# A change to a kernel

A Trainium2 kernel in raw Bass. Each change is traced through the code before it is run; then its result is given, and at the end why.

## The inputs

From the reference program:

~~~python
kernel_name = 'mk_prb_d1_jaxref_r8_260678'
_drawn_inputs = setup_inputs
def setup_inputs(seed: int=0):
    np.random.seed(seed)
    _w = jnp.asarray
    def _L0_attn_setup():
        import jax, jax.numpy as jnp
        import numpy as np
        DIM = 128
        HEADS = 16
        DIM_HEAD = 64
        SOFTCLAMP = 50.0
        def _rmsnorm(x, w):
            eps = jnp.finfo(x.dtype).eps
            var = jnp.mean(jnp.square(x), axis=-1, keepdims=True)
            return x * jax.lax.rsqrt(var + eps) * w
        def _head_rmsnorm(x, gamma):
            norm = jnp.linalg.norm(x, axis=-1, keepdims=True)
            normed = x / jnp.maximum(norm, 1e-12)
            scale = (gamma + 1.0) * DIM_HEAD ** 0.5
            return normed * scale[None, :, None, :]
        key = jax.random.key(seed)
        ks = jax.random.split(key, 7)
        b, n = (4, 256)
        di = HEADS * DIM_HEAD
        s = 0.02
        return {'tokens': jax.random.normal(ks[0], (b, n, DIM), dtype=jnp.float32), 'norm_w': jnp.ones((DIM,), dtype=jnp.float32), 'Wq': jax.random.normal(ks[1], (DIM, di), dtype=jnp.float32) * s, 'Wkv': jax.random.normal(ks[2], (DIM, 2 * di), dtype=jnp.float32) * s, 'Wo': jax.random.normal(ks[3], (di, DIM), dtype=jnp.float32) * s, 'q_gamma': jnp.zeros((HEADS, DIM_HEAD), dtype=jnp.float32), 'k_gamma': jnp.zeros((HEADS, DIM_HEAD), dtype=jnp.float32)}
    _L0_attn_in = _L0_attn_setup()
    def _L0_ffn_setup():
        import jax, jax.numpy as jnp
        import numpy as np
        LORA_DIM = 16
        LORA_TOKEN_INDEX = 1
        B, S, D, H = (4, 256, 128, 512)
        key = jax.random.key(seed)
        ks = jax.random.split(key, 6)
        x = jax.random.normal(ks[0], (B, S, D), dtype=jnp.float32)
        W1 = jax.random.normal(ks[1], (H, D), dtype=jnp.float32) * 0.02
        b1 = jnp.zeros((H,), dtype=jnp.float32)
        W2 = jax.random.normal(ks[2], (D, H), dtype=jnp.float32) * 0.02
        b2 = jnp.zeros((D,), dtype=jnp.float32)
        scale = jnp.asarray(0.001, dtype=jnp.float32)
        return {'x': x, 'W1': W1, 'b1': b1, 'W2': W2, 'b2': b2, 'scale': scale}
    _L0_ffn_in = _L0_ffn_setup()
    _d = {'L0_attn_tokens': _L0_attn_in['tokens'], 'L0_attn_norm_w': _L0_attn_in['norm_w'], 'L0_attn_Wq': _L0_attn_in['Wq'], 'L0_attn_Wkv': _L0_attn_in['Wkv'], 'L0_attn_Wo': _L0_attn_in['Wo'], 'L0_attn_q_gamma': _L0_attn_in['q_gamma'], 'L0_attn_k_gamma': _L0_attn_in['k_gamma'], 'L0_ffn_W1': _L0_ffn_in['W1'], 'L0_ffn_b1': _L0_ffn_in['b1'], 'L0_ffn_W2': _L0_ffn_in['W2'], 'L0_ffn_b2': _L0_ffn_in['b2'], 'L0_ffn_scale': _L0_ffn_in['scale']}
    _x0 = _d['L0_attn_tokens']
    _d['L0_attn_tokens'] = jax.random.normal(jax.random.fold_in(jax.random.key(seed), 1), (32, 256, 128), dtype=_x0.dtype)
    del _x0
    return _d
def setup_inputs(seed=0):
    import zlib
    import numpy as np
    out = dict(_drawn_inputs(seed))
    spreads = {'L0_attn_norm_w': (1.0, 0.6),
     'L0_attn_q_gamma': (0.0, 0.8),
     'L0_attn_k_gamma': (0.0, 0.8),
     'L0_ffn_b1': (0.0, 0.322),
     'L0_ffn_b2': (0.0, 0.1)}
    factors = {'L0_attn_Wq': 3.341, 'L0_attn_Wkv': 2.957, 'L0_attn_Wo': 2.948}
    for name, (base, spread) in spreads.items():
        noise = np.random.default_rng([zlib.crc32(name.encode()), seed]).standard_normal(out[name].shape)
        drawn = base * np.exp(spread * noise) if base else spread * noise
        out[name] = jnp.asarray(drawn.astype(out[name].dtype))
    for name, factor in factors.items():
        out[name] = (out[name] * factor).astype(out[name].dtype)
    return out
~~~

## The kernel

This version passes the check below. Parts that the changes do not touch are left out, as marked.

~~~python
from contextlib import ExitStack
import concourse.bass as bass
from concourse import mybir
F32 = mybir.dt.float32
F32R = mybir.dt.float32r
BF16 = mybir.dt.bfloat16
F16 = mybir.dt.float16
I32 = mybir.dt.int32
ALU = mybir.AluOpType
ACT = mybir.ActivationFunctionType
AX_X = mybir.AxisListType.X
P = 128
HEADS = 16
DH = 64
PAIRS = HEADS // 2
HIDDEN = 512
HC = HIDDEN // P
RANK = 4
BLOCK = 32
ROWS = 2 * BLOCK + 2 * RANK
SOFTCLAMP = 50.0
LN_EPS = 1e-5
RMS_EPS = 2.0 ** -23
NORM2_MIN = 1e-24
RSQRT_SEED = float(0x5F3759DF)
LIFT = 4.1588830833596715
AUX_BANKS = 3
AUX = [
    (1, "k", 0, 1), (1, "k", 1, 1), (1, "q", 2, 1),
    (2, "qkT", 4, 0), (2, "qkT", 5, 0),
    (3, "q", 3, 1), (3, "k", 2, 1),
    (4, "k", 3, 1), (4, "oT", 0, -1),
    (5, "oT", 1, -1), (5, "low", 0, 0),
    (6, "oT", 2, -1), (6, "v", 0, 1),
    (7, "oT", 3, -1), (7, "qkT", 6, 0),
    (8, "qkT", 7, 0), (8, "v", 1, 1),
    (9, "hid", 0, 0), (9, "hid", 1, 0),
    (10, "low", 1, 0),
    (11, "v", 2, 1), (11, "v", 3, 1), (11, "xhT", 0, 2),
    (12, "qkT", 0, 1), (12, "qkT", 1, 1),
    (13, "xnT", 0, 2),
    (14, "q", 0, 2), (14, "q", 1, 2),
    (15, "qkT", 2, 1), (15, "qkT", 3, 1),
]
assert len(AUX) % AUX_BANKS == 0
PER_BATCH = {"xhT": 1, "xnT": 1, "q": 4, "k": 4, "v": 4, "oT": 4, "low": 2, "qkT": 8, "hid": 2}
STAGE = {2: "turn", 1: "front", 0: "attn", -1: "back"}
SCORE_BANKS = 2
RING = 4
VALUES_LAG = 3
VECTOR_STEPS = [
    [("result",), ("sum", 0), ("select_rows",)],
    [("sum", 1), ("divide",), ("splits",)],
    [("splits",), ("select_low",)],
    [("divide",), ("splits",), ("sum", 2), ("norm_stats",)],
    [("sum", 3), ("sum", 4), ("normalise", 3, 0)],
    [("divide",), ("updates",), ("sum", 5)],
    [("sum", 6), ("splits",), ("sum", 7)],
    [("seed",), ("divide",), ("splits",)],
    [("splits",)],
    [("divide",), ("norm_apply",)],
    [("normalise", 0, 1), ("updates",)],
    [("splits",), ("divide",)],
    [("normalise", 1, 1), ("splits",)],
    [("divide",), ("normalise", 2, 1)],
    [("splits",)],
    [("splits",), ("divide",)],
]
POOL_STEPS = [
    [("lo",)],
    [("lo",)],
    [("lo",), ("square", 0)],
    [("lo",), ("square", 1)],
    [("lo",), ("square", 2)],
    [("lo",), ("square", 3)],
    [("lo",), ("rstd",)],
    [("lo",), ("newton", 0)],
    [("lo",), ("newton", 1)],
    [("lo",), ("newton", 2)],
    [("lo",), ("bias",)],
    [("lo",)],
    [("lo",)],
    [("lo",)],
    [("lo",)],
    [("lo",)],
]
SELECT_SLOT = 3
STORE_SLOT = 12
Y_PRODUCTS = {5: 4, 7: 2, 9: 3, 10: 6, 12: 2, 13: 5, 15: 2}
class Step:
    def __init__(self, half, odd, stages):
        self.half, self.odd, self.stages = half, odd, stages
        self.number = None if not isinstance(half, int) else 2 * half + odd
    def batch(self, ahead):
        m = self.odd + ahead
        return 2 * self.half + m, m % 2, self.half + m // 2
def stages_of(n, batches):
    out = set()
    if 0 <= n < batches:
        out.add("attn")
    if 0 <= n + 1 < batches:
        out.add("front")
    if 0 <= n + 2 < batches:
        out.add("turn")
        if n > -2:
            out.add("norm")
    if 0 <= n + 3 < batches:
        out.add("load")
    if 0 <= n - 1 < batches:
        out.add("back")
    if 0 <= n - 2 < batches:
        out.add("store")
    return out
def block_kernel(nc, tokens, norm_w, wq, wkv, wo, q_gamma, k_gamma, w1, b1, w2, b2, scale, out):
    batches, seq, dim = tokens.shape
    TT = seq // P
    assert dim == P and TT == 2 and wq.shape[1] == HEADS * DH and w1.shape[0] == HIDDEN and batches % 2 == 0
    QK = 2 * HEADS * DH
    QKV = QK + HEADS * DH
    with ExitStack() as ctx:
        def sb(name, shape, dt=F32):
            return ctx.enter_context(nc.sbuf_tensor(name, shape, dt))
        def sem(name):
            return ctx.enter_context(nc.semaphore(name))
        ps_scores = ctx.enter_context(nc.psum_tensor("ps_scores", [P, SCORE_BANKS, 512], F32))
        ps_o = ctx.enter_context(nc.psum_tensor("ps_o", [P, 2, 512], F32))
        ps_aux = ctx.enter_context(nc.psum_tensor("ps_aux", [P, AUX_BANKS, 512], F32))
        ps_y = ctx.enter_context(nc.psum_tensor("ps_y", [P, 512], F32))
        ident = sb("ident", [P, P])
# ... lines 130 to 151 left out
        rstd = sb("rstd", [P, 2, TT])
        xn = sb("xn", [P, 2, TT, P])
        xh = sb("xh", [P, TT, P])
        xnT = sb("xnT", [P, 2, seq])
        xhT_hi = sb("xhT_hi", [P, 2, seq], F32R)
        xhT_lo = sb("xhT_lo", [P, 2, seq], F32R)
        qk = sb("qk", [P, 2, TT, QK])
# ... lines 159 to 163 left out
        sq_k = sb("sq_k", [P, 2, 512])
# ... lines 165 to 167 left out
        rnorm = sb("rnorm", [P, TT * 2 * HEADS])
        newton_a = sb("newton_a", [P, TT * 2 * HEADS])
        newton_b = sb("newton_b", [P, TT * 2 * HEADS])
        heads_T = sb("heads_T", [P, PAIRS, 2, 2, seq], F16)
        v_hi = sb("v_hi", [P, 2, TT, HEADS, DH + 1], BF16)
        v_lo = sb("v_lo", [P, 2, TT, HEADS, DH], BF16)
        clamped = sb("clamped", [P, RING, TT * seq])
# ... lines 175 to 178 left out
        oT = sb("oT", [P, PAIRS, seq])
# ... lines 180 to 185 left out
        hid = sb("hid", [P, 2, HC, seq])
# ... lines 187 to 212 left out
        k_squared = sem("k_squared")
        norm2_made = sem("norm2_made")
        seed_made = sem("seed_made")
        newton_step = sem("newton_step")
        q_scaled = sem("q_scaled")
        qk_normed = sem("qk_normed")
        scores_done = sem("scores_done")
# ... lines 220 to 223 left out
        rden_made = sem("rden_made")
        o_normed = sem("o_normed")
        aux_filled = {k: sem(f"{k}_filled") for k in PER_BATCH}
        xT_hi_made = sem("xT_hi_made")
        xT_split = sem("xT_split")
        xnT_copied = sem("xnT_copied")
        k_copied = sem("k_copied")
        v_hi_made = sem("v_hi_made")
        v_split = sem("v_split")
        qkT_hi_made = sem("qkT_hi_made")
        qkT_split = sem("qkT_split")
        oT_copied = sem("oT_copied")
        sel_copied = sem("sel_copied")
        low_made = sem("low_made")
        weff_made = sem("weff_made")
        gelu_done = sem("gelu_done")
        y_filled = sem("y_filled")
        xb2_made = sem("xb2_made")
        y_added = sem("y_added")
        AUX_READ = {"xhT": (xT_split, 1), "xnT": (xnT_copied, 1), "q": (q_scaled, 1), "k": (k_copied, 1),
                    "v": (v_split, 1), "qkT": (qkT_split, 1),
                    "oT": (oT_copied, 1), "low": (weff_made, 1), "hid": (gelu_done, 2)}
        def wait(eng, s, value):
            if isinstance(value, int) and value <= 0:
                return
            eng.wait_ge(s, value)
# ... lines 250 to 260 left out
        def aux_tasks(st, slot, kinds):
            for i, (s, kind, k, ahead) in enumerate(AUX):
                if s == slot and kind in kinds and STAGE[ahead] in st.stages:
                    yield i, kind, k, ahead
        def head_of(st, slot, lag):
            ahead, head = (0, slot - lag) if slot >= lag else (-1, slot - lag + HEADS)
            there = "attn" if ahead == 0 else "back"
            return (ahead, head) if there in st.stages else None
        def run_all(eng, run):
            for n in range(-2, batches + 2):
                st = Step(n // 2, n % 2, stages_of(n, batches))
                st.before = stages_of(n - 1, batches)
                run(st)
        block = ctx.enter_context(nc.Block())
        @block.sync
        def _(sp):
            def x_of(b):
                return tokens[bass.ds(b, 1)].rearrange("o (t p) d -> p (o t) d", p=P)
# ... lines 279 to 293 left out
            def load_rows(st):
                b, par, _ = st.batch(1)
                normed, used = [v if isinstance(v, int) else sp.to_reg(v) for v in (b + 1, 3 * b)]
                sp.wait_ge(xn_made, normed)
                if isinstance(b, int) and b == 0:
                    sp.wait_ge(rows_cleared, 1)
                wait(sp, sel_copied, used)
                for j in range(2):
                    for at in range(0, ROWS, BLOCK):
                        sp.dma_start(sel_raw[at:at + 2 * RANK, j], xn[1 + j:4 * RANK + j:2, par, 0])\
                            .then_inc(rows_loaded, 16)
            def run(st):
                if "load" in st.stages:
                    b, par, _ = st.batch(3)
                    if not (isinstance(b, int) and b < 2):
                        wait(sp, xn_made, b - 1)
                        sp.dma_start(x_in[:, par], x_of(b)).then_inc(x_loaded[par], 16)
                if "attn" in st.stages:
                    b, par, _ = st.batch(0)
                    wait(sp, xb2_made, b - 1)
                    sp.dma_start(x_res[:, par], x_of(b)).then_inc(res_loaded[par], 16)
                for s in range(HEADS):
                    if "front" in st.stages and s == SELECT_SLOT:
                        load_rows(st)
                    if "store" in st.stages and s == STORE_SLOT:
                        b, par, _ = st.batch(-2)
                        wait(sp, y_added, b + 1)
                        sp.dma_start(out[bass.ds(b, 1)].rearrange("o (t p) d -> p (o t) d", p=P),
                                     y_sb[:, par]).then_inc(y_stored[par], 16)
# ... lines 323 to 326 left out
        def _(pe):
            def mm3(o, hi_l, lo_l, hi_r, lo_r, last=True):
                pe.matmul(o, hi_l, hi_r, start=True, stop=False)
                pe.matmul(o, hi_l, lo_r, start=False, stop=False)
                return pe.matmul(o, lo_l, hi_r, start=False, stop=last)
# ... lines 332 to 338 left out
            def aux(st, i, kind, k, ahead):
                wait_bank(pe, st, i)
                bank = ps_aux[:, i % AUX_BANKS, :]
                b, par, _ = st.batch(ahead)
                done = aux_filled[kind]
                if kind in ("xhT", "xnT"):
                    wait(pe, xn_made, b + 1)
                    for t in range(TT):
                        ins = pe.transpose(bank[:, t * P:(t + 1) * P], xh[:, t] if kind == "xhT" else xn[:, par, t],
                                           ident[:])
                elif kind in ("q", "k"):
                    t, c = k // 2, k % 2 + (0 if kind == "q" else 2)
                    if kind == "q" and k == 0:
                        if isinstance(b, int) and b == 0:
                            pe.wait_ge(w_split, 3)
                        wait(pe, xT_split, b + 1)
                    tok, col = slice(t * P, (t + 1) * P), slice(c * 512, (c + 1) * 512)
                    ins = mm3(bank, xhT_hi[:, par, tok], xhT_lo[:, par, tok], w_hi[:, col], w_lo[:, col])
                elif kind == "v":
                    t, c = k // 2, k % 2
                    tok, col = slice(t * P, (t + 1) * P), slice(QK + c * 512, QK + (c + 1) * 512)
                    ins = mm3(bank, xhT_hi[:, par, tok], xhT_lo[:, par, tok], w_hi[:, col], w_lo[:, col])
                elif kind == "qkT":
                    if k % 2 == 0:
                        wait(pe, qk_normed, 4 * b + k // 2 + 1)
                    for j in range(2):
                        for t in range(TT):
                            at = j * HEADS * DH + k * P
                            ins = pe.transpose(bank[:, (j * TT + t) * P:(j * TT + t + 1) * P],
                                               qk[:, par, t, at:at + P], ident[:])
                elif kind == "oT":
                    wait(pe, o_normed, PAIRS * b + 2 * k + 2)
                    for j in range(2):
                        for t in range(TT):
                            at = (2 * k + j) * P
                            ins = pe.transpose(bank[:, (j * TT + t) * P:(j * TT + t + 1) * P],
                                               o_sb[:, par, t, at:at + P], ident[:])
                elif kind == "low":
                    wait(pe, low_made, 2 * b + k + 1)
                    rows = low1[:].rearrange("p a b -> p (a b)") if k == 0 else low2[:].rearrange("p a b c -> p (a b c)")
                    ins = pe.matmul(bank, sel_rows[:, 1, :], rows, start=True, stop=True)
                elif kind == "hid":
                    if k == 0:
                        wait(pe, weff_made, 2 * b + 1)
                    for j in range(2):
                        ins = pe.matmul(bank[:, j * seq:(j + 1) * seq], w1_eff[:, 2 * k + j], xnT[:, par],
                                        start=True, stop=True)
                ins.then_inc(done, 1)
            def scores(st, pair):
                b, par, _ = st.batch(0)
                wait(pe, qkT_split, PAIRS * b + pair + 1)
                wait(pe, clamp_done, HEADS * b + 2 * pair)
                hi, lo, q, k = 0, 1, 0, 1
                for t in range(TT):
                    keys = slice(t * P, (t + 1) * P)
                    for i, (left, right) in enumerate(((hi, hi), (lo, hi), (hi, lo))):
                        for odd in range(2):
                            rows = slice(DH * odd, DH * odd + DH)
                            ins = pe.matmul(ps_scores[:, odd, t * seq:(t + 1) * seq],
                                            heads_T[rows, pair, left, k, keys], heads_T[rows, pair, right, q],
                                            start=(i == 0), stop=(i == 2))
                            if t == TT - 1 and i == 2:
                                ins.then_inc(scores_done, 1)
            def values(st, ahead, h):
                b, par, _ = st.batch(ahead)
# ... lines 404 to 439 left out
            def run(st):
                if st.number == 0:
                    pe.wait_ge(consts_loaded, 16 * 3)
                for s in range(HEADS):
                    if "attn" in st.stages and s % 2 == 0:
                        scores(st, s // 2)
                    for task in aux_tasks(st, s, PER_BATCH):
                        aux(st, *task)
                    if "back" in st.stages and s in Y_PRODUCTS:
                        result(st, sum(Y_PRODUCTS.get(i, 0) for i in range(s)), Y_PRODUCTS[s])
                    late = head_of(st, s, VALUES_LAG)
                    if late:
                        values(st, *late)
            run_all(pe, run)
        @block.scalar
        def _(act):
            def run(st):
                for s in range(HEADS):
                    if "attn" in st.stages:
                        b, par, _ = st.batch(0)
                        buf = s % RING
                        wait(act, scores_done, HEADS * b + s + 1)
                        wait(act, probs_done, HEADS * b + s + 1 - RING)
                        nc.scalar.activation(clamped[:, buf], ps_scores[:, s % SCORE_BANKS], ACT.Tanh).then_inc(clamp_done, 1)
                    late = head_of(st, s, 1)
                    if late:
                        ahead, h = late
                        b, par, _ = st.batch(ahead)
                        buf = h % RING
                        wait(act, clamp_done, HEADS * b + h + 1)
                        wait(act, attended, HEADS * b + h + 1 - RING)
                        nc.scalar.activation(probs[:, buf], clamped[:, buf], ACT.Exp, bias=LIFT,
                                             scale=SOFTCLAMP * DH ** -0.5).then_inc(probs_done, 1)
                    for i, kind, k, ahead in aux_tasks(st, s, ("xhT", "xnT", "q", "k", "v", "oT", "qkT", "hid")):
                        b, par, _ = st.batch(ahead)
                        bank = ps_aux[:, i % AUX_BANKS, :]
                        act.wait_ge(aux_filled[kind], PER_BATCH[kind] * b + k + 1)
                        if kind == "xhT":
                            nc.scalar.copy(xhT_hi[:, par], bank[:, 0:seq]).then_inc(xT_hi_made, 1)
                        elif kind == "xnT":
                            nc.scalar.copy(xnT[:, par], bank[:, 0:seq]).then_inc(xnT_copied, 1)
                        elif kind == "q":
                            wait(act, norm2_made, 8 * (b - 1) + 4 * (k // 2) + k % 2 + 1)
                            nc.scalar.activation(sq_q[:, k], bank, ACT.Square).then_inc(q_squared, 1)
                        elif kind == "k":
                            if k == 0:
                                wait(act, aux_filled["qkT"], PAIRS * (b - 1))
                            t, c = k // 2, 2 + k % 2
                            nc.scalar.copy(qk[:, par, t, c * 512:(c + 1) * 512], bank).then_inc(k_copied, 1)
                        elif kind == "v":
                            if k == 0:
                                wait(act, attended, HEADS * (b - 1))
                            t, c = k // 2, k % 2
                            nc.scalar.copy(v_hi[:, par, t, 8 * c:8 * c + 8, 0:DH],
                                           bank.rearrange("p (h d) -> p h d", d=DH)).then_inc(v_hi_made, 1)
                        elif kind == "oT":
                            nc.scalar.copy(oT[:, 2 * k:2 * k + 2], bank.rearrange("p (j t) -> p j t", j=2))\
                                .then_inc(oT_copied, 1)
                        elif kind == "qkT":
                            nc.scalar.copy(heads_T[:, k, 0].rearrange("p j t -> p (j t)"), bank)\
                                .then_inc(qkT_hi_made, 1)
                        elif kind == "hid":
                            for j in range(2):
                                c = 2 * k + j
                                nc.scalar.activation(hid[:, par, c], bank[:, j * seq:(j + 1) * seq], ACT.Gelu,
                                                     bias=b1_col[:, c:c + 1]).then_inc(gelu_done, 1)
            for c in range(3):
                part = slice(c * HEADS * DH, (c + 1) * HEADS * DH)
                act.wait_ge(w_scaled, c + 1)
                nc.scalar.copy(w_hi[:, part], w_raw[:, part]).then_inc(w_hi_made, 1)
            act.wait_ge(ffn_turned, 1)
            nc.scalar.copy(b1_col[:], ps_o[:, 0, 0:HC]).then_inc(ffn_copied, 1)
# ... lines 512 to 516 left out
        def _(dve):
            v = nc.vector
            v.memset(v_hi[:, :, :, :, DH:DH + 1], 1.0)
            def norm_stats(st):
                b, par, half = st.batch(2)
                dve.wait_ge(x_loaded[par], 16 * (half + 1))
                for t in range(TT):
                    v.bn_stats(stats[:, t], x_in[:, par, t]).then_inc(stats_made, 1)
            def norm_var(st):
                b, par, _ = st.batch(2)
                dve.wait_ge(stats_made, 2 * b + 2)
                v.memset(scratch[:], 0.0)
                for t in range(TT):
                    v.bn_aggr(mean_var[:, t], stats[:, t]).then_inc(meanvar_made, 1)
            def norm_eps(st):
                b, par, _ = st.batch(2)
                dve.wait_ge(meanvar_made, 2 * b + 2)
                v.tensor_scalar(var_eps[:, 0], mean_var[:, :, 1], LN_EPS, None, ALU.add).then_inc(vareps_made, 1)
                v.tensor_scalar(var_eps[:, 1], mean_var[:, :, 1], 1.0 + RMS_EPS, RMS_EPS * LN_EPS,
                                ALU.mult, ALU.add).then_inc(vareps_made, 1)
            def norm_apply(st):
                b, par, _ = st.batch(2)
                dve.wait_ge(rstd_made, b + 1)
                wait(dve, aux_filled["xhT"], b)
                wait(dve, aux_filled["xnT"], b - 1)
                wait(dve, rows_loaded, 16 * 6 * (b - 1))
                for j in range(2):
                    for t in range(TT):
                        o = xn[:, par, t] if j == 0 else xh[:, t]
                        ins = v.tensor_scalar(o, x_in[:, par, t], mean_var[:, t, 0:1], rstd[:, j, t:t + 1],
                                              ALU.subtract, ALU.mult)
                ins.then_inc(xn_made, 1)
            def xT_lo(st, bank):
                b, par, _ = st.batch(2)
                dve.wait_ge(xT_hi_made, b + 1)
                v.tensor_tensor(xhT_lo[:, par], bank[:, 0:seq], xhT_hi[:, par].bitcast(F32), ALU.subtract).then_inc(xT_split, 1)
            def sum_squares(st, k):
                b, _, _ = st.batch(1)
                t, c = k // 4, k % 4
                if c < 2:
                    squares = sq_q[:, 2 * t + c]
                    dve.wait_ge(q_squared, 4 * b + 2 * t + c + 1)
                else:
                    squares = sq_k[:, c - 2]
                    dve.wait_ge(k_squared, 4 * b + 2 * t + c - 1)
                v.tensor_reduce(norm2[:, 8 * k:8 * k + 8], squares.rearrange("p (h d) -> p h d", d=DH),
                                AX_X, ALU.add).then_inc(norm2_made, 1)
            def rsqrt_safe(st):
                b, _, _ = st.batch(1)
                dve.wait_ge(norm2_made, 8 * b + 8)
                v.tensor_scalar(norm2_safe[:], norm2[:], NORM2_MIN, None, ALU.max).then_inc(seed_made, 1)
            def rsqrt_seed(st):
                b, _, _ = st.batch(1)
                dve.wait_ge(seed_made, 3 * b + 1)
                wait(dve, qk_normed, 4 * b)
                v.tensor_scalar(minus_half_norm2[:], norm2[:], NORM2_MIN, -0.5, ALU.max, ALU.mult).then_inc(seed_made, 1)
                v.tensor_scalar(rnorm[:].bitcast(I32), norm2_safe[:].bitcast(I32), -0.5, RSQRT_SEED,
                                ALU.mult, ALU.add).then_inc(seed_made, 1)
            def normalise(st, c, ahead):
                b, par, _ = st.batch(ahead)
                if c == 0:
                    dve.wait_ge(newton_step, 12 * b + 12)
                    dve.wait_ge(q_scaled, 4 * b + 4)
                    dve.wait_ge(k_copied, 4 * b + 4)
                part = qk[:, par].rearrange("p t (j n) -> p (t j) n", j=2)[:, :, c * 4 * DH:(c + 1) * 4 * DH]\
                    .rearrange("p a (h d) -> p a h d", d=DH)
                r = rnorm[:].rearrange("p (a h) -> p a h", h=HEADS)[:, :, 4 * c:4 * c + 4]
                v.tensor_tensor(part, part, r.unsqueeze(3).to_broadcast([P, 2 * TT, 4, DH]), ALU.mult)\
                    .then_inc(qk_normed, 1)
            def divide(st, ahead, pair):
                b, par, _ = st.batch(ahead)
                got = ps_o[:, pair % 2, 0:4 * (DH + 1)].rearrange("p (a d) -> p a d", d=DH + 1)
                dve.wait_ge(attended, HEADS * b + 2 * pair + 2)
                v.reciprocal(rden[:, pair % 2], got[:, :, DH]).then_inc(rden_made, 1)
                dve.wait_ge(rden_made, PAIRS * b + pair + 1)
                if pair == 0:
                    wait(dve, aux_filled["oT"], 4 * (b - 1))
                v.tensor_tensor(o_sb[:, par, :, pair * P:(pair + 1) * P].rearrange("p t (j d) -> p t j d", d=DH),
                                got[:, :, 0:DH].rearrange("p (t j) d -> p t j d", j=2),
                                rden[:, pair % 2].rearrange("p (t j) -> p t j", j=2).unsqueeze(3)
                                .to_broadcast([P, TT, 2, DH]), ALU.mult).then_inc(o_normed, 1)
# ... lines 598 to 604 left out
            def aux(st, i, kind, k, ahead):
                b, par, _ = st.batch(ahead)
                bank = ps_aux[:, i % AUX_BANKS, :]
                if kind == "xhT":
                    xT_lo(st, bank)
                elif kind == "q":
                    dve.wait_ge(q_squared, 4 * b + k + 1)
                    if k == 0:
                        wait(dve, aux_filled["qkT"], PAIRS * (b - 1))
                    t, c = k // 2, k % 2
                    v.tensor_tensor(qk[:, par, t, c * 512:(c + 1) * 512], bank, g_bc[:, c * 512:(c + 1) * 512],
                                    ALU.mult).then_inc(q_scaled, 1)
                elif kind == "v":
                    dve.wait_ge(v_hi_made, 4 * b + k + 1)
                    t, c = k // 2, k % 2
                    v.tensor_tensor(v_lo[:, par, t, 8 * c:8 * c + 8], bank.rearrange("p (h d) -> p h d", d=DH),
                                    v_hi[:, par, t, 8 * c:8 * c + 8, 0:DH], ALU.subtract).then_inc(v_split, 1)
                elif kind == "qkT":
                    dve.wait_ge(qkT_hi_made, PAIRS * b + k + 1)
                    v.tensor_tensor(heads_T[:, k, 1].rearrange("p j t -> p (j t)"), bank,
                                    heads_T[:, k, 0].rearrange("p j t -> p (j t)"), ALU.subtract)\
                        .then_inc(qkT_split, 1)
                elif kind == "low":
                    dve.wait_ge(aux_filled["low"], 2 * b + k + 1)
                    if k == 1:
                        wait(dve, y_filled, b - 1)
                    o, base = (w1_eff[:], w1T) if k == 0 else (w2_eff[:, par], w2T)
                    v.scalar_tensor_tensor(o, bank.rearrange("p (c n) -> p c n", c=HC), scale_col[:, 0:1], base[:],
                                           ALU.mult, ALU.add)\
                        .then_inc(weff_made, 1)
# ... lines 635 to 653 left out
            def product_of_scales():
                dve.wait_ge(gammas_loaded, 16 * 2)
                v.tensor_scalar(g_raw, g_raw, 1.0, None, ALU.add).then_inc(gammas_made, 1)
                dve.wait_ge(gammas_made, 1)
                v.scalar_tensor_tensor(g_bc[:], g_raw[:, 0], DH / SOFTCLAMP, g_raw[:, 1],
                                       ALU.mult, ALU.mult).then_inc(gammas_made, 1)
            def run(st):
                if st.number == 0:
                    dve.wait_ge(consts_loaded, 16 * 3)
                for s in range(HEADS):
                    tasks = list(aux_tasks(st, s, ("xhT", "q", "v", "qkT", "low")))
                    for what, *k in VECTOR_STEPS[s]:
                        if what == "updates":
                            for task in tasks:
                                if task[1] == "low":
                                    aux(st, *task)
                        elif what == "splits":
                            for task in tasks:
                                if task[1] != "low":
                                    aux(st, *task)
                        elif what == "divide":
                            late = head_of(st, s, VALUES_LAG + 1)
                            if late and late[1] % 2 == 1:
                                divide(st, late[0], late[1] // 2)
                        elif what == "result" and "store" in st.stages:
                            result(st)
                        elif what == "select_rows" and "attn" in st.stages:
                            select_rows(st)
                        elif what == "select_low" and "attn" in st.stages:
                            select_low(st)
                        elif what == "sum" and "front" in st.stages:
                            sum_squares(st, *k)
                        elif what == "seed" and "front" in st.stages:
                            rsqrt_safe(st)
                            rsqrt_seed(st)
                        elif what == "normalise" and STAGE[k[1]] in st.stages:
                            normalise(st, *k)
                        elif what == "norm_stats" and "norm" in st.stages:
                            norm_stats(st)
                            norm_var(st)
                            norm_eps(st)
                        elif what == "norm_apply" and "norm" in st.stages:
                            norm_apply(st)
# ... lines 697 to 716 left out
        def _(pool):
# ... lines 718 to 746 left out
            def square(st, k):
                b, par, _ = st.batch(1)
                t, c = k // 2, 2 + k % 2
                part = qk[:, par, t, c * 512:(c + 1) * 512]
                pool.wait_ge(k_copied, 4 * b + k + 1)
                wait(pool, norm2_made, 8 * b + 4 * t + c - 3)
                g.tensor_tensor(sq_k[:, k % 2], part, part, ALU.mult).then_inc(k_squared, 1)
            def newton(st, turn):
                b, _, _ = st.batch(1)
                if turn == 0:
                    pool.wait_ge(seed_made, 3 * b + 3)
                n = 12 * b + 4 * turn
                def after(k):
                    wait(pool, newton_step, n + k)
                after(0)
                g.tensor_tensor(newton_a[:], rnorm[:], rnorm[:], ALU.mult).then_inc(newton_step, 1)
                after(1)
                g.tensor_tensor(newton_b[:], newton_a[:], minus_half_norm2[:], ALU.mult).then_inc(newton_step, 1)
                after(2)
                g.tensor_tensor(newton_a[:], newton_b[:], newton_c[:], ALU.add).then_inc(newton_step, 1)
                after(3)
                g.tensor_tensor(rnorm[:], rnorm[:], newton_a[:], ALU.mult).then_inc(newton_step, 1)
# ... lines 769 to 780 left out
            def run(st):
                if st.number == 0:
                    pool.wait_ge(consts_loaded, 16 * 3)
                for s in range(HEADS):
                    for what, *k in POOL_STEPS[s]:
                        if what == "lo":
                            late = head_of(st, s, 1)
                            if late:
                                lo_part(st, *late)
                        elif what == "square" and "front" in st.stages:
                            square(st, *k)
                        elif what == "newton" and "front" in st.stages:
                            newton(st, *k)
                        elif what == "bias" and "back" in st.stages:
                            add_bias(st)
                        elif what == "rstd" and "norm" in st.stages:
                            norm_rstd(st)
            run_all(pool, run)
_INS = ["L0_attn_tokens", "L0_attn_norm_w", "L0_attn_Wq", "L0_attn_Wkv", "L0_attn_Wo", "L0_attn_q_gamma",
        "L0_attn_k_gamma", "L0_ffn_W1", "L0_ffn_b1", "L0_ffn_W2", "L0_ffn_b2", "L0_ffn_scale"]
def kernel(**inputs):
# ... lines 802 to 807 left out
    for name in _INS:
# ... lines 809 to 812 left out
        args.append(nc.dram_tensor(f"in_{name}_dram", a.shape, _mybir.dt.from_np(a.dtype), kind="ExternalInput").ap())
    shape = tuple(inputs["L0_attn_tokens"].shape)
    out = nc.dram_tensor("out_0_dram", shape, _mybir.dt.float32, kind="ExternalOutput").ap()
# ... lines 816 to 819 left out
~~~

## The check

Each version is built for the chip and then run in the instruction-level simulator with its race detector on. The run must end, and the outputs must be finite and agree with the reference within bounds. A version can fail by a data race, a semaphore race, a deadlock, NaN or inf, wrong values, a read of memory that it has not written, or a refusal by the build. The simulator fills memory that was never written with NaN and refuses most reads of bytes that still belong to an earlier tile. The race detector takes semaphore waits and drains, with what follows from them, as order. Queue order serves between TensorE's matmuls and transposes, except in the row-tile case below; on another engine it does not order a compute instruction's write after an earlier compute instruction's read, whatever the distance. It also counts as data races, when nothing orders them, two engines on one PSUM bank and 32-partition quadrant, reads included; two matmuls from different row tiles of one tiling mode into one bank and quadrant; and two Pool instructions in which different Q7 cores both read or both write the same 16 partitions, the cores being counted from each operand's start partition. A wait on an engine's compute instruction covers its earlier compute instructions. Most reads of SBUF or PSUM bytes last written under another tensor's name are refused, padding included.

## Change 1, to the kernel above

~~~diff
--- before.py
+++ after.py
@@ -26,67 +26,67 @@
 LIFT = 4.1588830833596715
 AUX_BANKS = 3
 AUX = [
-    (1, "k", 0, 1), (1, "k", 1, 1), (1, "q", 2, 1),
-    (2, "qkT", 4, 0), (2, "qkT", 5, 0),
-    (3, "q", 3, 1), (3, "k", 2, 1),
-    (4, "k", 3, 1), (4, "oT", 0, -1),
-    (5, "oT", 1, -1), (5, "low", 0, 0),
-    (6, "oT", 2, -1), (6, "v", 0, 1),
-    (7, "oT", 3, -1), (7, "qkT", 6, 0),
-    (8, "qkT", 7, 0), (8, "v", 1, 1),
+    (1, "q", 2, 1), (1, "q", 3, 1),
+    (2, "oT", 0, -1), (2, "oT", 1, -1),
+    (3, "k", 2, 1), (3, "k", 3, 1),
+    (4, "oT", 2, -1),
+    (5, "v", 0, 1), (5, "v", 1, 1),
+    (6, "oT", 3, -1), (6, "low", 0, 0),
+    (7, "v", 2, 1), (7, "v", 3, 1),
     (9, "hid", 0, 0), (9, "hid", 1, 0),
     (10, "low", 1, 0),
-    (11, "v", 2, 1), (11, "v", 3, 1), (11, "xhT", 0, 2),
-    (12, "qkT", 0, 1), (12, "qkT", 1, 1),
-    (13, "xnT", 0, 2),
-    (14, "q", 0, 2), (14, "q", 1, 2),
-    (15, "qkT", 2, 1), (15, "qkT", 3, 1),
+    (11, "xT", 0, 2),
+    (13, "q", 0, 2), (13, "q", 1, 2),
+    (15, "k", 0, 2), (15, "k", 1, 2),
 ]
 assert len(AUX) % AUX_BANKS == 0
-PER_BATCH = {"xhT": 1, "xnT": 1, "q": 4, "k": 4, "v": 4, "oT": 4, "low": 2, "qkT": 8, "hid": 2}
+PER_BATCH = {"xT": 1, "q": 4, "k": 4, "v": 4, "oT": 4, "low": 2, "hid": 2}
+CHUNKS = 4
 STAGE = {2: "turn", 1: "front", 0: "attn", -1: "back"}
 SCORE_BANKS = 2
 RING = 4
 VALUES_LAG = 3
 VECTOR_STEPS = [
-    [("result",), ("sum", 0), ("select_rows",)],
-    [("sum", 1), ("divide",), ("splits",)],
-    [("splits",), ("select_low",)],
-    [("divide",), ("splits",), ("sum", 2), ("norm_stats",)],
-    [("sum", 3), ("sum", 4), ("normalise", 3, 0)],
-    [("divide",), ("updates",), ("sum", 5)],
-    [("sum", 6), ("splits",), ("sum", 7)],
-    [("seed",), ("divide",), ("splits",)],
-    [("splits",)],
+    [("result",), ("normalise", 3, 0)],
+    [("divide",), ("splits",), ("sum", 0)],
+    [("sum", 1), ("halves", 3, 0), ("sum", 4)],
+    [("divide",), ("sum", 5), ("select_rows",)],
+    [("select_low",), ("sum", 2), ("sum", 3)],
+    [("divide",), ("splits",)],
+    [("updates",), ("sum", 6), ("sum", 7), ("seed",)],
+    [("divide",), ("splits",)],
+    [("norm_stats",)],
     [("divide",), ("norm_apply",)],
     [("normalise", 0, 1), ("updates",)],
-    [("splits",), ("divide",)],
-    [("normalise", 1, 1), ("splits",)],
-    [("divide",), ("normalise", 2, 1)],
-    [("splits",)],
-    [("splits",), ("divide",)],
+    [("divide",), ("splits",), ("halves", 0, 1)],
+    [("normalise", 1, 1), ("halves", 1, 1)],
+    [("divide",), ("splits",)],
+    [("normalise", 2, 1), ("halves", 2, 1)],
+    [("divide",)],
 ]
 POOL_STEPS = [
+    [("lo",), ("square", 0)],
+    [("lo",), ("square", 1)],
     [("lo",)],
     [("lo",)],
-    [("lo",), ("square", 0)],
-    [("lo",), ("square", 1)],
     [("lo",), ("square", 2)],
     [("lo",), ("square", 3)],
-    [("lo",), ("rstd",)],
+    [("lo",)],
     [("lo",), ("newton", 0)],
     [("lo",), ("newton", 1)],
     [("lo",), ("newton", 2)],
+    [("lo",), ("rstd",)],
     [("lo",), ("bias",)],
     [("lo",)],
     [("lo",)],
     [("lo",)],
     [("lo",)],
-    [("lo",)],
 ]
-SELECT_SLOT = 3
+HALF_STEPS = {0: (3, 0), 11: (0, 1), 12: (1, 1), 14: (2, 1)}
+TURN_STEPS = {3: (3, 0), 12: (0, 1), 13: (1, 1), 15: (2, 1)}
+SELECT_SLOT = 1
 STORE_SLOT = 12
-Y_PRODUCTS = {5: 4, 7: 2, 9: 3, 10: 6, 12: 2, 13: 5, 15: 2}
+Y_PRODUCTS = {4: 4, 6: 4, 8: 4, 10: 3, 11: 2, 12: 4, 14: 3}
 class Step:
     def __init__(self, half, odd, stages):
         self.half, self.odd, self.stages = half, odd, stages
@@ -168,7 +168,8 @@
         rnorm = sb("rnorm", [P, TT * 2 * HEADS])
         newton_a = sb("newton_a", [P, TT * 2 * HEADS])
         newton_b = sb("newton_b", [P, TT * 2 * HEADS])
-        heads_T = sb("heads_T", [P, PAIRS, 2, 2, seq], F16)
+        halves16 = sb("halves16", [P, 2, 2, PAIRS // CHUNKS, TT * 2, P], F16)
+        heads_T = sb("heads_T", [P, 2, PAIRS, TT, 2, P], F16)
         v_hi = sb("v_hi", [P, 2, TT, HEADS, DH + 1], BF16)
         v_lo = sb("v_lo", [P, 2, TT, HEADS, DH], BF16)
         clamped = sb("clamped", [P, RING, TT * seq])
@@ -224,14 +225,14 @@
         rden_made = sem("rden_made")
         o_normed = sem("o_normed")
         aux_filled = {k: sem(f"{k}_filled") for k in PER_BATCH}
-        xT_hi_made = sem("xT_hi_made")
         xT_split = sem("xT_split")
         xnT_copied = sem("xnT_copied")
         k_copied = sem("k_copied")
         v_hi_made = sem("v_hi_made")
         v_split = sem("v_split")
-        qkT_hi_made = sem("qkT_hi_made")
-        qkT_split = sem("qkT_split")
+        half_hi_made = sem("half_hi_made")
+        half_lo_made = sem("half_lo_made")
+        heads_turned = [sem(f"heads_turned{c}") for c in range(CHUNKS)]
         oT_copied = sem("oT_copied")
         sel_copied = sem("sel_copied")
         low_made = sem("low_made")
@@ -240,8 +241,8 @@
         y_filled = sem("y_filled")
         xb2_made = sem("xb2_made")
         y_added = sem("y_added")
-        AUX_READ = {"xhT": (xT_split, 1), "xnT": (xnT_copied, 1), "q": (q_scaled, 1), "k": (k_copied, 1),
-                    "v": (v_split, 1), "qkT": (qkT_split, 1),
+        AUX_READ = {"xT": (xT_split, 1), "q": (q_scaled, 1), "k": (k_copied, 1),
+                    "v": (v_split, 1),
                     "oT": (oT_copied, 1), "low": (weff_made, 1), "hid": (gelu_done, 2)}
         def wait(eng, s, value):
             if isinstance(value, int) and value <= 0:
@@ -266,6 +267,9 @@
             ahead, head = (0, slot - lag) if slot >= lag else (-1, slot - lag + HEADS)
             there = "attn" if ahead == 0 else "back"
             return (ahead, head) if there in st.stages else None
+        def chunk_of(par, c):
+            return qk[:, par].rearrange("p t (j n) -> p (t j) n", j=2)[:, :, c * 4 * DH:(c + 1) * 4 * DH]\
+                .rearrange("p b (a n) -> p a b n", n=P)
         def run_all(eng, run):
             for n in range(-2, batches + 2):
                 st = Step(n // 2, n % 2, stages_of(n, batches))
@@ -302,6 +306,14 @@
                     for at in range(0, ROWS, BLOCK):
                         sp.dma_start(sel_raw[at:at + 2 * RANK, j], xn[1 + j:4 * RANK + j:2, par, 0])\
                             .then_inc(rows_loaded, 16)
+            def turn_heads(st, c, ahead):
+                b, _, _ = st.batch(ahead)
+                wait(sp, scores_done, HEADS * (b - 1) + 4 * c + 4)
+                for half, made in enumerate((half_hi_made, half_lo_made)):
+                    sp.wait_ge(made, CHUNKS * b + c + 1)
+                    sp.dma_start(heads_T[:, half, 2 * c:2 * c + 2].rearrange("p a t j n -> p (a t j) n"),
+                                 halves16[:, c % 2, half].rearrange("p a b n -> p (a b n)"),
+                                 transpose=True).then_inc(heads_turned[c], 16)
             def run(st):
                 if "load" in st.stages:
                     b, par, _ = st.batch(3)
@@ -315,6 +327,8 @@
                 for s in range(HEADS):
                     if "front" in st.stages and s == SELECT_SLOT:
                         load_rows(st)
+                    if s in TURN_STEPS and STAGE[TURN_STEPS[s][1]] in st.stages:
+                        turn_heads(st, *TURN_STEPS[s])
                     if "store" in st.stages and s == STORE_SLOT:
                         b, par, _ = st.batch(-2)
                         wait(sp, y_added, b + 1)
@@ -341,11 +355,12 @@
                 bank = ps_aux[:, i % AUX_BANKS, :]
                 b, par, _ = st.batch(ahead)
                 done = aux_filled[kind]
-                if kind in ("xhT", "xnT"):
+                if kind == "xT":
                     wait(pe, xn_made, b + 1)
                     for t in range(TT):
-                        ins = pe.transpose(bank[:, t * P:(t + 1) * P], xh[:, t] if kind == "xhT" else xn[:, par, t],
-                                           ident[:])
+                        pe.transpose(bank[:, t * P:(t + 1) * P], xh[:, t], ident[:])
+                    for t in range(TT):
+                        ins = pe.transpose(bank[:, seq + t * P:seq + (t + 1) * P], xn[:, par, t], ident[:])
                 elif kind in ("q", "k"):
                     t, c = k // 2, k % 2 + (0 if kind == "q" else 2)
                     if kind == "q" and k == 0:
@@ -358,14 +373,6 @@
                     t, c = k // 2, k % 2
                     tok, col = slice(t * P, (t + 1) * P), slice(QK + c * 512, QK + (c + 1) * 512)
                     ins = mm3(bank, xhT_hi[:, par, tok], xhT_lo[:, par, tok], w_hi[:, col], w_lo[:, col])
-                elif kind == "qkT":
-                    if k % 2 == 0:
-                        wait(pe, qk_normed, 4 * b + k // 2 + 1)
-                    for j in range(2):
-                        for t in range(TT):
-                            at = j * HEADS * DH + k * P
-                            ins = pe.transpose(bank[:, (j * TT + t) * P:(j * TT + t + 1) * P],
-                                               qk[:, par, t, at:at + P], ident[:])
                 elif kind == "oT":
                     wait(pe, o_normed, PAIRS * b + 2 * k + 2)
                     for j in range(2):
@@ -386,16 +393,16 @@
                 ins.then_inc(done, 1)
             def scores(st, pair):
                 b, par, _ = st.batch(0)
-                wait(pe, qkT_split, PAIRS * b + pair + 1)
+                if pair % 2 == 0:
+                    wait(pe, heads_turned[pair // 2], 32 * (b + 1))
                 wait(pe, clamp_done, HEADS * b + 2 * pair)
                 hi, lo, q, k = 0, 1, 0, 1
                 for t in range(TT):
-                    keys = slice(t * P, (t + 1) * P)
                     for i, (left, right) in enumerate(((hi, hi), (lo, hi), (hi, lo))):
                         for odd in range(2):
                             rows = slice(DH * odd, DH * odd + DH)
                             ins = pe.matmul(ps_scores[:, odd, t * seq:(t + 1) * seq],
-                                            heads_T[rows, pair, left, k, keys], heads_T[rows, pair, right, q],
+                                            heads_T[rows, left, pair, t, k], heads_T[rows, right, pair, :, q],
                                             start=(i == 0), stop=(i == 2))
                             if t == TT - 1 and i == 2:
                                 ins.then_inc(scores_done, 1)
@@ -470,20 +477,19 @@
                         wait(act, attended, HEADS * b + h + 1 - RING)
                         nc.scalar.activation(probs[:, buf], clamped[:, buf], ACT.Exp, bias=LIFT,
                                              scale=SOFTCLAMP * DH ** -0.5).then_inc(probs_done, 1)
-                    for i, kind, k, ahead in aux_tasks(st, s, ("xhT", "xnT", "q", "k", "v", "oT", "qkT", "hid")):
+                    for i, kind, k, ahead in aux_tasks(st, s, ("xT", "q", "k", "v", "oT", "hid")):
                         b, par, _ = st.batch(ahead)
                         bank = ps_aux[:, i % AUX_BANKS, :]
                         act.wait_ge(aux_filled[kind], PER_BATCH[kind] * b + k + 1)
-                        if kind == "xhT":
-                            nc.scalar.copy(xhT_hi[:, par], bank[:, 0:seq]).then_inc(xT_hi_made, 1)
-                        elif kind == "xnT":
-                            nc.scalar.copy(xnT[:, par], bank[:, 0:seq]).then_inc(xnT_copied, 1)
+                        if kind == "xT":
+                            nc.scalar.copy(xhT_hi[:, par], bank[:, 0:seq])
+                            nc.scalar.copy(xnT[:, par], bank[:, seq:2 * seq]).then_inc(xnT_copied, 1)
                         elif kind == "q":
-                            wait(act, norm2_made, 8 * (b - 1) + 4 * (k // 2) + k % 2 + 1)
+                            wait(act, norm2_made, 8 * (b - 1) + k + 1)
                             nc.scalar.activation(sq_q[:, k], bank, ACT.Square).then_inc(q_squared, 1)
                         elif kind == "k":
                             if k == 0:
-                                wait(act, aux_filled["qkT"], PAIRS * (b - 1))
+                                wait(act, half_lo_made, CHUNKS * (b - 1))
                             t, c = k // 2, 2 + k % 2
                             nc.scalar.copy(qk[:, par, t, c * 512:(c + 1) * 512], bank).then_inc(k_copied, 1)
                         elif kind == "v":
@@ -495,14 +501,17 @@
                         elif kind == "oT":
                             nc.scalar.copy(oT[:, 2 * k:2 * k + 2], bank.rearrange("p (j t) -> p j t", j=2))\
                                 .then_inc(oT_copied, 1)
-                        elif kind == "qkT":
-                            nc.scalar.copy(heads_T[:, k, 0].rearrange("p j t -> p (j t)"), bank)\
-                                .then_inc(qkT_hi_made, 1)
                         elif kind == "hid":
                             for j in range(2):
                                 c = 2 * k + j
                                 nc.scalar.activation(hid[:, par, c], bank[:, j * seq:(j + 1) * seq], ACT.Gelu,
                                                      bias=b1_col[:, c:c + 1]).then_inc(gelu_done, 1)
+                    if s in HALF_STEPS and STAGE[HALF_STEPS[s][1]] in st.stages:
+                        c, ahead = HALF_STEPS[s]
+                        b, par, _ = st.batch(ahead)
+                        act.wait_ge(qk_normed, CHUNKS * b + c + 1)
+                        wait(act, heads_turned[(c + 2) % CHUNKS], 32 * (b + c // 2))
+                        nc.scalar.copy(halves16[:, c % 2, 0], chunk_of(par, c)).then_inc(half_hi_made, 1)
             for c in range(3):
                 part = slice(c * HEADS * DH, (c + 1) * HEADS * DH)
                 act.wait_ge(w_scaled, c + 1)
@@ -537,8 +546,7 @@
             def norm_apply(st):
                 b, par, _ = st.batch(2)
                 dve.wait_ge(rstd_made, b + 1)
-                wait(dve, aux_filled["xhT"], b)
-                wait(dve, aux_filled["xnT"], b - 1)
+                wait(dve, aux_filled["xT"], b)
                 wait(dve, rows_loaded, 16 * 6 * (b - 1))
                 for j in range(2):
                     for t in range(TT):
@@ -548,7 +556,7 @@
                 ins.then_inc(xn_made, 1)
             def xT_lo(st, bank):
                 b, par, _ = st.batch(2)
-                dve.wait_ge(xT_hi_made, b + 1)
+                dve.wait_ge(xnT_copied, b + 1)
                 v.tensor_tensor(xhT_lo[:, par], bank[:, 0:seq], xhT_hi[:, par].bitcast(F32), ALU.subtract).then_inc(xT_split, 1)
             def sum_squares(st, k):
                 b, _, _ = st.batch(1)
@@ -583,6 +591,11 @@
                 r = rnorm[:].rearrange("p (a h) -> p a h", h=HEADS)[:, :, 4 * c:4 * c + 4]
                 v.tensor_tensor(part, part, r.unsqueeze(3).to_broadcast([P, 2 * TT, 4, DH]), ALU.mult)\
                     .then_inc(qk_normed, 1)
+            def halves(st, c, ahead):
+                b, par, _ = st.batch(ahead)
+                dve.wait_ge(half_hi_made, CHUNKS * b + c + 1)
+                v.tensor_tensor(halves16[:, c % 2, 1], chunk_of(par, c), halves16[:, c % 2, 0], ALU.subtract)\
+                    .then_inc(half_lo_made, 1)
             def divide(st, ahead, pair):
                 b, par, _ = st.batch(ahead)
                 got = ps_o[:, pair % 2, 0:4 * (DH + 1)].rearrange("p (a d) -> p a d", d=DH + 1)
@@ -605,12 +618,12 @@
             def aux(st, i, kind, k, ahead):
                 b, par, _ = st.batch(ahead)
                 bank = ps_aux[:, i % AUX_BANKS, :]
-                if kind == "xhT":
+                if kind == "xT":
                     xT_lo(st, bank)
                 elif kind == "q":
                     dve.wait_ge(q_squared, 4 * b + k + 1)
                     if k == 0:
-                        wait(dve, aux_filled["qkT"], PAIRS * (b - 1))
+                        wait(dve, half_hi_made, CHUNKS * (b - 1))
                     t, c = k // 2, k % 2
                     v.tensor_tensor(qk[:, par, t, c * 512:(c + 1) * 512], bank, g_bc[:, c * 512:(c + 1) * 512],
                                     ALU.mult).then_inc(q_scaled, 1)
@@ -619,11 +632,6 @@
                     t, c = k // 2, k % 2
                     v.tensor_tensor(v_lo[:, par, t, 8 * c:8 * c + 8], bank.rearrange("p (h d) -> p h d", d=DH),
                                     v_hi[:, par, t, 8 * c:8 * c + 8, 0:DH], ALU.subtract).then_inc(v_split, 1)
-                elif kind == "qkT":
-                    dve.wait_ge(qkT_hi_made, PAIRS * b + k + 1)
-                    v.tensor_tensor(heads_T[:, k, 1].rearrange("p j t -> p (j t)"), bank,
-                                    heads_T[:, k, 0].rearrange("p j t -> p (j t)"), ALU.subtract)\
-                        .then_inc(qkT_split, 1)
                 elif kind == "low":
                     dve.wait_ge(aux_filled["low"], 2 * b + k + 1)
                     if k == 1:
@@ -661,7 +669,7 @@
                 if st.number == 0:
                     dve.wait_ge(consts_loaded, 16 * 3)
                 for s in range(HEADS):
-                    tasks = list(aux_tasks(st, s, ("xhT", "q", "v", "qkT", "low")))
+                    tasks = list(aux_tasks(st, s, ("xT", "q", "v", "low")))
                     for what, *k in VECTOR_STEPS[s]:
                         if what == "updates":
                             for task in tasks:
@@ -686,6 +694,8 @@
                         elif what == "seed" and "front" in st.stages:
                             rsqrt_safe(st)
                             rsqrt_seed(st)
+                        elif what == "halves" and STAGE[k[1]] in st.stages:
+                            halves(st, *k)
                         elif what == "normalise" and STAGE[k[1]] in st.stages:
                             normalise(st, *k)
                         elif what == "norm_stats" and "norm" in st.stages:
@@ -749,7 +759,7 @@
                 t, c = k // 2, 2 + k % 2
                 part = qk[:, par, t, c * 512:(c + 1) * 512]
                 pool.wait_ge(k_copied, 4 * b + k + 1)
-                wait(pool, norm2_made, 8 * b + 4 * t + c - 3)
+                wait(pool, norm2_made, 8 * b + (k + 3 if k >= 2 else k - 1))
                 g.tensor_tensor(sq_k[:, k % 2], part, part, ALU.mult).then_inc(k_squared, 1)
             def newton(st, turn):
                 b, _, _ = st.batch(1)
~~~

### Trace

1. Hunks in order:
 - `AUX`: 21 tasks over 3 banks; `qkT` is gone and `xhT`/`xnT` become `xT`. `VECTOR_STEPS`, `POOL_STEPS`, `HALF_STEPS`, `TURN_STEPS`, `SELECT_SLOT`, `Y_PRODUCTS` set new slots.
 - Buffers: `halves16` (F16) is new and `heads_T` gets a new layout.
 - Semaphores: `half_hi_made`, `half_lo_made` and `heads_turned[4]` replace the `qkT` ones.
 - SP: `turn_heads`, two transposing DMAs per chunk.
 - PE: four transposes in `xT`; `scores` waits on `heads_turned` and indexes anew.
 - ACT: two `xT` copies with one increment, a new `sq_q` wait, a `k` wait on `half_lo_made`, and the hi copies.
 - DVE: `halves`, `norm_apply` and `xT_lo` waits, a `q` wait on `half_hi_made`.
 - Pool: the `square` wait.

2. Layout. `chunk_of` gives [P, a=2, b=4, n=128] with b = (t j), the shape of `halves16[:, c % 2, 0]`. Chunk c holds columns 256c..256c+255 of q and k, which are pairs 2c and 2c+1. The DMA input flattens (a b n) to 1024 columns; the output is (a t j) by 128, eight blocks in the same order. `heads_T[rows, left, pair, t, k]` is 64x128 and `heads_T[rows, right, pair, :, q]` is 64x2x128, 256 columns in t order, matching the 256 output columns. The values match the old ones.

3. Is the DMA legal? The Trainium skill's DMA page asks for HWDGE, a 2-byte dtype, an SBUF destination, a partition count in multiples of 16 and 32-byte alignment. SP, F16, 128 partitions and 256-byte blocks satisfy these. That page also warns of two transposing streams; only SP transposes in the printed code. How the builder treats an eight-block output is not printed, but the block order is the natural one.

4. `halves16` reuse, two buffers. ACT waits `heads_turned[(c + 2) % CHUNKS], 32 * (b + c // 2)`. Chunk 0: [2] at 32b, the chunk 2 of batch b-1. Chunk 1: [3] at 32b. Chunk 2: [0] at 32(b+1). Chunk 3: [1] at 32(b+1). Each is the previous user of the buffer, both DMAs counted. DVE writes the lo half after `half_hi_made`, so it inherits that wait.

5. `heads_T` reuse. SP waits `scores_done, HEADS * (b - 1) + 4 * c + 4`, all four heads of the chunk in batch b-1. The increments sit on the last matmuls, so earlier reads are covered. PE reads after 32(b+1), which needs both DMAs complete. Could next-batch increments meet an earlier wait? The next DMA on [c] follows `scores_done`, which follows PE's wait on that count; ACT's wait precedes its own next chunk-c hi copy. There is no such race.

6. `qk` reuse. At slot 13 of step n, DVE writes q0 of batch n+2 into the parity of batch n. `half_hi_made` at 4(n+1) covers ACT's hi reads. Does anything order DVE's own lo read of chunk 3 (slot 2) before that write? Queue order does not. PE at slot 12 waits `heads_turned[3]` for pair 6, then fills q0 at slot 13; ACT waits for that fill and raises `q_squared`, on which DVE waits. `heads_turned[3]` follows `half_lo_made`, so the read is ordered. For k, `half_lo_made` at 4(n+1) covers DVE's reads, and ACT's own reads precede those. Pool's square reads precede `newton`, `normalise` and the halves.

7. Sum order is 0,1,4,5,2,3,6,7. The q sums k=0..3 are the first four, so `8 * (b - 1) + k + 1` fits. For `sq_k`: square 0 needs the previous sum 6, count 8b-1; square 1 needs 8b; square 2 needs sum 2, count 8b+5; square 3 needs 8b+6. The expression gives -1, 0, 5, 6. Overwriting `norm2` in the next batch follows `normalise`, which waits `newton_step` after `seed_made`.

8. `xT`. ACT's two copies end in `xnT_copied`; a wait on it covers the first copy, so DVE reads the bank and `xhT_hi` after both. The bank is released by `xT_split`, after DVE. `norm_apply` waits `aux_filled["xT"], b`, whose last transpose covers both `xh` and `xn`. Overwriting `xnT` at slot 11 follows `hid` of the same parity at slot 9, since ACT waited for those fills.

9. Deadlock: DVE's `norm_apply` (slot 9) waits on Pool's `rstd` in slot 10, after `lo` of head 9. That needs Exp of head 9 in ACT slot 10, which needs `attended` through head 5 (PE slot 8) and a clamp of head 10 (scores pair 5, PE slot 10). PE slots 9 and 10 need low0 and v2/v3 splits from DVE slots 6 and 7, and bank drains by divides no later than slot 9. That `divide` stands before `norm_apply`. `var_eps` comes from DVE slot 8. On the printed lines no edge leads back to `norm_apply`; `lo_part` and `values` are unseen.

10. SP: `load_rows` in slot 1 of step n waits `sel_copied` at 3(n+1), now produced in DVE slot 3. DVE reaches that slot with `halves(3,0)`, whose hi copy waits `heads_turned[1]`, issued in SP slot 13 a step earlier. `turn_heads(3,0)` follows in slot 3 and is first needed by pair 6 at slot 12. `select_rows` and `select_low` are partly unseen.

11. Chunks 0 to 2: normalise in DVE slots 10, 12, 14; hi in ACT 11, 12, 14; lo in DVE 11, 12, 14; DMAs in SP 12, 13, 15. In ACT slot 11 the `xT` copies come before the hi copy, and in DVE slot 11 `splits` comes before `halves`, so they agree. ACT's chunk 2 in slot 14 waits [0], issued in SP slot 12 with `scores_done` 16n+4 long met. The store in slot 12 stands after that DMA and needs only slot 0's result.

12. Banks: 17 q0 follows 14 hid1, 18 q1 follows 15 low1, 19 k0 follows 16 xT, 20 k1 follows 17 q0; next step 0 q2 follows 18. Task 3 oT1 follows q2, scaled in DVE slot 1 before the slot 3 divide. oT3 at slot 6 needs pair 7, divided in slot 3. Every split and update task has a DVE slot: 1, 5, 7, 11, 13 and 6, 10. `Y_PRODUCTS` still sums to 24. `wait_bank` and `result` are unseen.

13. First trips: step -2 runs only xT, q0, q1, k0, k1 for batch 0; the waits at 4(b-1) are negative and skipped. Step -1 turns chunks 0 to 2 of batch 0, and step 0 turns chunk 3. PE waits 32 on each. The last batch has its chunk 3 in its own `attn` step. Each `halves16` byte is written before its DMA.

14. Space: `heads_T` stays 16 KiB per partition; `halves16` adds 2·2·2·4·128·2 bytes = 8 KiB. The total cannot be formed from the printed lines.

15. Weighing: no fault was found. The riskiest access is DVE's q write into `qk` after its own lo read, closed by PE's `heads_turned[3]` wait through `aux_filled["q"]` and `q_squared`. Remaining doubt lies in space and the builder's handling of the block transpose. The forecast is a pass.

Verdict before the run: it passes the check (chance of passing: 75 in 100).

### Result

The version passed the check. It also gave the right result on a Trainium2 chip.

## Why change 1 passed

A near version failed with a data race:

~~~text
RaceCondition: Single-core race (core 0)
WRITE(sq_k) without proper synchronization with prior op READ(sq_k) which is DVE instruction #30, but this WRITE is only synchronized with DVE instructions through #28.
Prior Instruction I-20469 : DVE TensorReduce wait:S[k_squared]>=1 out=[dt.float32@norm2_set+16:[[64, 128], [1, 8]]] in=[dt.float32@sq_k_set:[[1024, 128], [64, 8], [1, 64]]] op=AluOpType.add axis=AxisListType.X  update:S[norm2_made]++1
[cut]
~~~

From that version to this one:

~~~diff
--- before.py
+++ after.py
@@ -486,5 +486,5 @@
                             nc.scalar.copy(xnT[:, par], bank[:, seq:2 * seq]).then_inc(xnT_copied, 1)
                         elif kind == "q":
-                            wait(act, norm2_made, 8 * (b - 1) + 4 * (k // 2) + k % 2 + 1)
+                            wait(act, norm2_made, 8 * (b - 1) + k + 1)
                             nc.scalar.activation(sq_q[:, k], bank, ACT.Square).then_inc(q_squared, 1)
                         elif kind == "k":
@@ -760,5 +760,5 @@
                 part = qk[:, par, t, c * 512:(c + 1) * 512]
                 pool.wait_ge(k_copied, 4 * b + k + 1)
-                wait(pool, norm2_made, 8 * b + 4 * t + c - 3)
+                wait(pool, norm2_made, 8 * b + (k + 3 if k >= 2 else k - 1))
                 g.tensor_tensor(sq_k[:, k % 2], part, part, ALU.mult).then_inc(k_squared, 1)
             def newton(st, turn):
~~~

The summing order is the fragile place. The new `VECTOR_STEPS` runs the sums as 0, 1, 4, 5, 2, 3, 6, 7, so in batch b `norm2_made` reaches 8b+5 only after `("sum", 2)`, the read of `sq_k[:, 0]` made by square 0. Square 2 writes that half again. Its wait, `8 * b + (k + 3 if k >= 2 else k - 1)`, gives 8b+5; square 3 gets 8b+6 and follows `("sum", 3)`. Squares 0 and 1 wait 8b-1 and 8b, the counts of sums 6 and 7 of the batch before.

The near version kept `8 * b + 4 * t + c - 3`, which for square 2 is 8b+3, and the third sum is now sum 4. Its message names the DVE `TensorReduce` that writes `norm2_set+16` (sum 2) as #30, with the write synchronized through #28 only. Sum 4 is two sums earlier, so #28 is likely that one. The write of `sq_k` is likely square 2; the message cuts off before naming it.

In the old kernel the sums ran 0 to 7, so 8b+3 was sum 2 itself. The rule that an engine-to-engine reuse needs a wait reaching the last read comes from the check's text and the message.

The trace in hindsight. The forecast was right. Step 7 decided it: it recounted the sums as 0, 1, 4, 5, 2, 3, 6, 7 and matched square 2 to 8b+5 and square 3 to 8b+6, which is exactly what the near version lacked. Steps 9, 10 and 12 leaned on left-out `lo_part`, `values`, `select_rows`, `select_low`, `wait_bank` and `result`, and said that these were unseen or partly unseen. The result settles the doubts of steps 3 and 14: the build took the block transpose and found the space, and the chip gave the right result.

To carry over. When a change reorders the steps that raise a counting semaphore, recompute each wait on that count as the position of the step it must follow, for every buffer that is reused.
